# A change to a kernel

A Trainium2 kernel in Tile for eight cores. Each change is traced through the code before it is run; then its result is given, and at the end why.

## The inputs

From the reference program:

~~~python
kernel_name = 'mk_macaron_d1_jaxref_r4_257eb4'
_drawn_inputs = setup_float32
def setup_float32(seed: int=0):
    np.random.seed(seed)
    _w = jnp.asarray
    def _L0_attn_setup():
        import jax, jax.numpy as jnp
        import numpy as np
        MASK_VAL = -1000000000.0
        D_MODEL = 256
        N_HEADS = 16
        key = jax.random.key(0)
        ks = jax.random.split(key, 7)
        b, n, d = (2, 512, D_MODEL)
        def xavier(k, shape):
            fan_in, fan_out = (shape[1], shape[0])
            lim = float(np.sqrt(6.0 / (fan_in + fan_out)))
            return jax.random.uniform(k, shape, jnp.float32, -lim, lim)
        return {'x': jax.random.normal(ks[0], (b, n, d), jnp.float32), 'Wq': xavier(ks[1], (d, d)), 'bq': jnp.zeros((d,), jnp.float32), 'Wkv': xavier(ks[2], (2 * d, d)), 'bkv': jnp.zeros((2 * d,), jnp.float32), 'Wo': xavier(ks[3], (d, d)), 'bo': jnp.zeros((d,), jnp.float32)}
    _L0_attn_in = _L0_attn_setup()
    def _L0_ffn_setup():
        import jax, jax.numpy as jnp
        import numpy as np
        CAPACITY_FACTOR = 1.25
        key = jax.random.key(0)
        ks = jax.random.split(key, 6)
        B, S, H, E = (4, 1024, 256, 8)
        scale = 1.0 / np.sqrt(H)
        return {'tokens': jax.random.normal(ks[0], (B, S, H), dtype=jnp.float32), 'gate_w': jax.random.normal(ks[1], (E, H), dtype=jnp.float32) * scale, 'w1': jax.random.normal(ks[2], (E, H, H), dtype=jnp.float32) * scale, 'b1': jax.random.normal(ks[3], (E, H), dtype=jnp.float32) * 0.01, 'w2': jax.random.normal(ks[4], (E, H, H), dtype=jnp.float32) * scale, 'b2': jax.random.normal(ks[5], (E, H), dtype=jnp.float32) * 0.01}
    _L0_ffn_in = _L0_ffn_setup()
    _d = {'L0_attn_x': _L0_attn_in['x'], 'L0_attn_Wq': _L0_attn_in['Wq'], 'L0_attn_bq': _L0_attn_in['bq'], 'L0_attn_Wkv': _L0_attn_in['Wkv'], 'L0_attn_bkv': _L0_attn_in['bkv'], 'L0_attn_Wo': _L0_attn_in['Wo'], 'L0_attn_bo': _L0_attn_in['bo'], 'L0_ffn_gate_w': _L0_ffn_in['gate_w'], 'L0_ffn_w1': _L0_ffn_in['w1'], 'L0_ffn_b1': _L0_ffn_in['b1'], 'L0_ffn_w2': _L0_ffn_in['w2'], 'L0_ffn_b2': _L0_ffn_in['b2']}
    _x0 = _d['L0_attn_x']
    _d['L0_attn_x'] = jax.random.normal(jax.random.fold_in(jax.random.key(0), 1), (8, 1024, 256), dtype=_x0.dtype)
    del _x0
    return _d
def setup_float32(seed=0):
    import zlib
    import numpy as np
    out = dict(_drawn_inputs(seed))
    spreads = {'L0_attn_bq': (0.0, 0.8), 'L0_attn_bkv': (0.0, 0.1), 'L0_attn_bo': (0.0, 0.1)}
    factors = {}
    for name, (base, spread) in spreads.items():
        noise = np.random.default_rng([zlib.crc32(name.encode()), seed]).standard_normal(out[name].shape)
        drawn = base * np.exp(spread * noise) if base else spread * noise
        out[name] = jnp.asarray(drawn.astype(out[name].dtype))
    for name, factor in factors.items():
        out[name] = (out[name] * factor).astype(out[name].dtype)
    return out
def setup_inputs():
    return {k: jnp.asarray(v).astype(jnp.bfloat16) for k, v in setup_float32(0).items()}
~~~

## The kernel

This version passes the check below.

~~~python
from concourse import mybir, bass
from concourse.masks import make_identity
BF = mybir.dt.bfloat16
F32 = mybir.dt.float32
I32 = mybir.dt.int32
AF = mybir.ActivationFunctionType
ALU = mybir.AluOpType
AX = mybir.AxisListType
RANKS = [list(range(8))]
EPS = 1e-5
CAP = 1280.0
def input_shard_spec():
    return {"L0_attn_x": (("core_a", "core_b", "hbm"), None, None)}
class K:
    pass
CHUNKS = [[0, 1], [2, 3], [4, 5], [6, 7]]
CH = {t: (c, i) for c, ts in enumerate(CHUNKS) for i, t in enumerate(ts)}
def load_all(k):
    nc, c = k.nc, k.const
    ins = k.ins
    k.xs = [c.tile([128, len(ts), 256], BF, name=f"xs{i}") for i, ts in enumerate(CHUNKS)]
    k.wq = c.tile([128, 2, 256], BF, name="wq")
    k.wk = c.tile([128, 2, 256], BF, name="wk")
    k.wv = c.tile([128, 2, 256], BF, name="wv")
    k.wo = c.tile([128, 2, 256], BF, name="wo")
    k.gate = c.tile([8, 256], BF, name="gate")
    k.brow = c.tile([1, 4, 256], BF, name="brow")
    warm = c.tile([1, 2], F32, name="warm")
    nc.vector.memset(warm[:], 0.0)
    k.wkv_in = ins["L0_attn_Wkv"][:, :].rearrange("(o p) i -> p o i", p=128)
    nc.scalar.dma_start(out=k.wq[:], in_=ins["L0_attn_Wq"][:, :].rearrange("(o p) i -> p o i", p=128))
    load_x(k, 0)
    nc.sync.dma_start(out=k.wk[:], in_=k.wkv_in[:, 0:2])
    nc.scalar.dma_start(out=k.brow[:, 0, :], in_=ins["L0_attn_bq"][None, :])
    nc.sync.dma_start(out=k.brow[:, 1:3, :], in_=ins["L0_attn_bkv"][None, :].rearrange("o (a d) -> o a d", a=2))
    nc.scalar.activation(warm[:], warm[:], AF.Exp)
    load_x(k, 1)
    nc.sync.dma_start(out=k.wv[:], in_=k.wkv_in[:, 2:4])
    load_x(k, 2)
    nc.sync.dma_start(out=k.wo[:], in_=ins["L0_attn_Wo"][:, :].rearrange("(o p) i -> p o i", p=128))
    load_x(k, 3)
    nc.sync.dma_start(out=k.gate[:], in_=ins["L0_ffn_gate_w"][:, :])
    nc.sync.dma_start(out=k.brow[:, 3, :], in_=ins["L0_attn_bo"][None, :])
def load_x(k, c):
    a, b = 128 * CHUNKS[c][0], 128 * CHUNKS[c][-1] + 128
    k.nc.sync.dma_start(out=k.xs[c][:], in_=k.ins["L0_attn_x"][0, a:b, :].rearrange("(t p) d -> p t d", p=128))
def constants(k):
    nc, c = k.nc, k.const
    k.zer = c.tile([128, 512], BF, name="zer")
    nc.vector.memset(k.zer[:], 0.0)
    k.ident = c.tile([128, 128], BF, name="ident")
    make_identity(nc, k.ident[:])
    k.hsel = c.tile([128, 8], BF, name="hsel")
    nc.gpsimd.memset(k.hsel[:], 1.0)
    nc.gpsimd.affine_select(out=k.hsel[:], in_=k.hsel[:], compare_op=ALU.is_ge, fill=0.0, base=0, pattern=[[-16, 8]], channel_multiplier=1)
    nc.gpsimd.affine_select(out=k.hsel[:], in_=k.hsel[:], compare_op=ALU.is_ge, fill=0.0, base=15, pattern=[[16, 8]], channel_multiplier=-1)
    k.mhalf = c.tile([128, 2], F32, name="mhalf")
    nc.vector.memset(k.mhalf[:], -0.5)
    k.ones = c.tile([128, 256], BF, name="ones")
    nc.vector.memset(k.ones[:], 1.0)
    k.fail = c.tile([128, 4], BF, name="fail")
    nc.vector.memset(k.fail[:], 0.0)
    k.cm1 = c.tile([128, 8], F32, name="cm1")
    k.cm2 = c.tile([128, 8], F32, name="cm2")
    nc.vector.memset(k.cm1[:], 0.0)
    nc.vector.memset(k.cm2[:], 0.0)
    k.rstd = {}
    k.l1s = c.tile([128, 8, 8], F32, name="l1s")
    for n, w in (("wqT", 256), ("wkT", 256), ("wvT", 256), ("woT", 264), ("wgl", 8)):
        setattr(k, n, c.tile([128, 2, w], BF, name=n))
def masks(k):
    nc, c = k.nc, k.const
    k.mask = c.tile([128, 2, 64], BF, name="mask")
    nc.gpsimd.memset(k.mask[:], 1.0)
    for p0 in (0, 64):
        nc.gpsimd.affine_select(out=k.mask[p0:p0 + 64], in_=k.mask[p0:p0 + 64],
                                compare_op=ALU.is_ge, fill=0.0, base=0, pattern=[[0, 2], [1, 64]], channel_multiplier=-1)
def diag_tiles(k):
    k.pd = [k.pq.tile([128, 4, 256], BF, name=f"pd{i}") for i in range(8)]
    for p in k.pd:
        k.nc.gpsimd.memset(p[:, :, 0:64], 0.0)
def v_consts(k, i):
    nc = k.nc
    ts = CHUNKS[i]
    v = named(k, [128, len(ts), 16, 17], f"v{i}")
    nc.gpsimd.memset(v[:, :, :, 16], 1.0)
    for h in range(2):
        vz = named(k, [128, len(ts), 8, 2, 17], f"vz{i}{h}")
        nc.gpsimd.memset(vz[64:128, :, :, 0, :], 0.0)
        nc.gpsimd.memset(vz[0:64, :, :, 1, :], 0.0)
def norm_weights(k):
    k.hsel2 = k.const.tile([128, 8], BF, name="hsel2")
    k.nc.gpsimd.tensor_scalar(out=k.hsel2[:], in0=k.hsel[:], scalar1=10.25, scalar2=None, op0=ALU.mult)
def block_mask(k):
    nc, c = k.nc, k.const
    k.bm = c.tile([128, 8, 128], BF, name="bm")
    nc.vector.tensor_copy(k.bm[:], k.hsel[:].unsqueeze(2).to_broadcast([128, 8, 128]))
def named(k, shape, name):
    if name not in k.names:
        k.names[name] = k.const.tile(shape, BF, name=name)
    return k.names[name]
def psA(k, shape=None, dtype=F32):
    return psS(k, (128, 2, 512 if dtype == F32 else 1024), dtype)[:, 0, :]
def psB(k, dtype=F32):
    return k.pB.tile([128, 512 if dtype == F32 else 1024], dtype, name="B", tag="B")
def psC(k):
    return k.pC.tile([128, 512], F32, name="C", tag="C")
def psS(k, shape=(128, 2, 512), dtype=F32):
    return k.pS.tile(list(shape), dtype, name="S", tag="S")
def weights_T(k, src, dst, ps):
    nc = k.nc
    for db in range(2):
        for ob in range(2):
            nc.tensor.transpose(ps[:, db * 256 + ob * 128: db * 256 + ob * 128 + 128], src[:, ob, db * 128:db * 128 + 128], k.ident[:])
    nc.scalar.copy(dst[:].rearrange("p d o -> p (d o)"), ps[:, 0:512])
def weights_rest(k):
    nc, c = k.nc, k.const
    gf = c.tile([8, 256], F32, name="gf")
    gm = c.tile([8, 1], F32, name="gm")
    nc.vector.tensor_reduce(out=gm[:], in_=k.gate[:], op=ALU.add, axis=AX.X)
    nc.vector.tensor_scalar(out=gm[:], in0=gm[:], scalar1=1.0 / 256.0, scalar2=None, op0=ALU.mult)
    nc.vector.tensor_scalar(out=gf[:], in0=k.gate[:], scalar1=gm[:, 0:1], scalar2=None, op0=ALU.subtract)
    ghl = c.tile([8, 2, 256], BF, name="ghl")
    nc.vector.tensor_copy(ghl[:, 0, :], gf[:])
    nc.vector.tensor_sub(ghl[:, 1, :], gf[:], ghl[:, 0, :])
    k.ghl = ghl
def weights_gate(k):
    nc, c, ghl = k.nc, k.const, k.ghl
    pg = psB(k, BF)
    for i in range(2):
        for db in range(2):
            nc.tensor.transpose(pg[:, (i * 2 + db) * 8:(i * 2 + db) * 8 + 8], ghl[:, i, db * 128:db * 128 + 128], k.ident[0:8, 0:8])
    k.gT = c.tile([128, 2, 2, 8], BF, name="gT")
    nc.vector.tensor_copy(k.gT[:].rearrange("p a b e -> p (a b e)"), pg[:, 0:32])
def weights_out_T(k):
    ps = psB(k, BF)
    for fb in range(2):
        for ob in range(2):
            k.nc.tensor.transpose(ps[:, fb * 256 + ob * 128: fb * 256 + ob * 128 + 128],
                                  k.wo[:, ob, fb * 128:fb * 128 + 128], k.ident[:])
    return ps
def weights_out2(k):
    nc, c = k.nc, k.const
    pw = psB(k)
    for fb in range(2):
        n = 0
        for ob in range(2):
            for i in range(2):
                nc.tensor.matmul(pw[:, fb * 8:fb * 8 + 8], k.wo[:, ob, fb * 128:fb * 128 + 128], k.gT[:, i, ob, :],
                                 start=(n == 0), stop=(n == 3))
                n += 1
    for i in range(2):
        for b in range(2):
            nc.tensor.matmul(pw[:, 16 + i * 2 + b:17 + i * 2 + b], k.brow[:, 2 + i, b * 128:b * 128 + 128], k.ones[0:1, 0:1],
                             start=True, stop=True)
    wgf = c.tile([128, 2, 8], F32, name="wgf")
    bcol = k.bcol = c.tile([128, 4], BF, name="bcol")
    nc.vector.tensor_copy(wgf[:].rearrange("p a e -> p (a e)"), pw[:, 0:16])
    nc.vector.tensor_copy(bcol[:], pw[:, 16:20])
    nc.vector.tensor_copy(k.woT[:, :, 256:264], wgf[:])
    nc.vector.tensor_sub(k.wgl[:], wgf[:], k.woT[:, :, 256:264])
def weights_out3(k):
    nc, c = k.nc, k.const
    bcol = k.bcol
    pc = psB(k)
    nc.tensor.matmul(pc[0:1, 0:256], k.ones[0:1, 0:1], k.brow[:, 3, :], start=True, stop=False)
    nc.tensor.matmul(pc[0:1, 256:264], bcol[:, 2:3], k.gT[:, 0, 0, :], start=False, stop=False)
    nc.tensor.matmul(pc[0:1, 256:264], bcol[:, 3:4], k.gT[:, 0, 1, :], start=False, stop=False)
    nc.tensor.matmul(pc[0:1, 256:264], bcol[:, 2:3], k.gT[:, 1, 0, :], start=False, stop=False)
    nc.tensor.matmul(pc[0:1, 256:264], bcol[:, 3:4], k.gT[:, 1, 1, :], start=False, stop=False)
    for fb in range(2):
        nc.tensor.matmul(pc[0:1, 256:264], bcol[:, fb:fb + 1], k.wgl[:, fb, :], start=False, stop=False)
        nc.tensor.matmul(pc[0:1, 0:264], bcol[:, fb:fb + 1], k.woT[:, fb, :], start=False, stop=(fb == 1))
    cf = c.tile([1, 264], F32, name="cf")
    k.crow = c.tile([1, 2, 264], BF, name="crow")
    nc.vector.tensor_copy(cf[:], pc[0:1, 0:264])
    nc.gpsimd.tensor_copy(k.crow[:, 0, :], cf[:])
    nc.gpsimd.tensor_tensor(out=k.crow[:, 1, :], in0=cf[:], in1=k.crow[:, 0, :], op=ALU.subtract)
def weights_out4(k):
    nc, c = k.nc, k.const
    pb = psB(k)
    nc.tensor.matmul(pb[:, 0:264], k.ones[0:1, 0:128], k.crow[:, 0, :], start=True, stop=False)
    nc.tensor.matmul(pb[:, 0:264], k.ones[0:1, 0:128], k.crow[:, 1, :], start=False, stop=True)
    k.cb = c.tile([128, 264], F32, name="cb")
    nc.vector.tensor_copy(k.cb[:], pb[:, 0:264])
def ln_stats(k, c):
    nc, w = k.nc, k.work
    n = len(CHUNKS[c])
    xs = k.xs[c]
    mv = k.const.tile([128, n, 2], F32, name=f"mv{c}")
    ve = k.const.tile([128, n], F32, name=f"ve{c}")
    st = w.tile([128, n, 6], F32, name="st")
    for t in range(n):
        nc.vector.bn_stats(out=st[:, t, :], in_=xs[:, t, :])
    for t in range(n):
        nc.vector.bn_aggr(out=mv[:, t, :], in_=st[:, t, :])
    nc.vector.tensor_scalar(out=ve[:], in0=mv[:, :, 1], scalar1=EPS, scalar2=None, op0=ALU.add)
    rstd = k.const.tile([128, n], F32, name=f"rstd{c}")
    k.rstd[c] = rstd
    nc.gpsimd.tensor_tensor(out=rstd[:], in0=ve[:], in1=k.mhalf[:, 0:n], op=ALU.pow)
    k.mv[c], k.ve[c] = mv, ve
def ln_apply(k, c, eng=None):
    n = len(CHUNKS[c])
    xs, mv = k.xs[c], k.mv[c]
    xn = k.const.tile([128, n, 256], BF, name=f"xn{c}")
    for t in range(n):
        (eng or k.nc.vector).tensor_scalar(out=xn[:, t, :], in0=xs[:, t, :], scalar1=mv[:, t, 0:1], scalar2=k.rstd[c][:, t:t + 1],
                                           op0=ALU.subtract, op1=ALU.mult)
    k.xn[c] = xn
def xn_transpose_mm(k, c, px):
    n = len(CHUNKS[c])
    for t in range(n):
        for db in range(2):
            k.nc.tensor.transpose(px[:, db * 128 * n + t * 128:db * 128 * n + t * 128 + 128], k.xn[c][:, t, db * 128:db * 128 + 128], k.ident[:])
def xn_copy(k, c, px, act=False):
    n = len(CHUNKS[c])
    xT = k.const.tile([128, 2, 128 * n], BF, name=f"xT{c}")
    (k.nc.scalar.copy if act else k.nc.vector.tensor_copy)(xT[:], px[:, 0:256 * n].rearrange("p (d n) -> p d n", d=2))
    k.xT[c] = xT
def xn_transpose(k, c, px):
    xn_transpose_mm(k, c, px)
    xn_copy(k, c, px)
def qk_bias(k, c, which, ps):
    m = 128 * len(CHUNKS[c])
    for g in range(2):
        k.nc.tensor.matmul(ps[:, g * m:g * m + m], k.brow[:, which, 128 * g:128 * g + 128], k.ones[0:1, 0:m],
                           start=(g == 0), stop=False, skip_group_check=True)
def qk_mm(k, c, which, ps, bias=False):
    m = 128 * len(CHUNKS[c])
    wT = (k.wqT, k.wkT)[which]
    for g in range(2):
        for db in range(2):
            k.nc.tensor.matmul(ps[:, g * m:g * m + m], wT[:, db, 128 * g:128 * g + 128], k.xT[c][:, db, :], start=(not bias and db == 0),
                               stop=(db == 1), skip_group_check=True)
def bias_cols(k, ps):
    for i in range(4):
        k.nc.tensor.matmul(ps[:, i:i + 1], k.brow[:, i // 2, 128 * (i % 2):128 * (i % 2) + 128], k.ones[0:1, 0:1], start=True, stop=True)
    k.bqk = k.const.tile([128, 4], F32, name="bqk")
    k.nc.vector.tensor_copy(k.bqk[:], ps[:, 0:4])
def qk_evac(k, c, which, ps, act=False):
    m = 128 * len(CHUNKS[c])
    dst = named(k, [128, 2, m], f"{'qk'[which]}T{c}")
    (k.qT, k.kT)[which][c] = dst
    src = ps[:, 0:2 * m].rearrange("p (g n) -> p g n", g=2)
    if act:
        k.nc.scalar.copy(dst[:], src)
    else:
        k.nc.vector.tensor_tensor(out=dst[:], in0=src, in1=k.bqk[:, 2 * which:2 * which + 2].unsqueeze(2).to_broadcast([128, 2, m]), op=ALU.add)
def qk_part(k, c, which, ps):
    qk_mm(k, c, which, ps)
    qk_evac(k, c, which, ps)
def qb_piece(k, t, g, eng):
    c, i = CH[t]
    qb = named(k, [128, 2, 8, 128], f"qB{t}")
    eng.tensor_tensor(out=qb[:, g], in0=k.qT[c][:, g, 128 * i:128 * i + 128].unsqueeze(1).to_broadcast([128, 8, 128]),
                      in1=k.bm[:], op=ALU.mult)
    k.qB[t] = qb
def make_qb(k, t, mask, engs):
    c, i = CH[t]
    qb = named(k, [128, 2, 8, 128], f"qB{t}")
    for g in range(2):
        engs[g].tensor_tensor(out=qb[:, g], in0=k.qT[c][:, g, 128 * i:128 * i + 128].unsqueeze(1).to_broadcast([128, 8, 128]),
                              in1=mask[:], op=ALU.mult)
    k.qB[t] = qb
def v_mm(k, c, t, ps):
    for db in range(2):
        k.nc.tensor.matmul(ps[:, 0:256], k.xT[c][:, db, t * 128:t * 128 + 128], k.wvT[:, db, :], start=(db == 0), stop=(db == 1))
def v_tile(k, c, t):
    ps = psB(k)
    v_mm(k, c, t, ps)
    v_evac(k, c, t, ps)
def v_evac(k, c, t, ps, act=False):
    nc = k.nc
    n = len(CHUNKS[c])
    v = named(k, [128, n, 16, 17], f"v{c}")
    k.v[c] = v
    (nc.scalar.copy if act else nc.vector.tensor_copy)(v[:, t, :, 0:16], ps[:, 0:256].rearrange("p (h j) -> p h j", j=16))
    z0, z1 = [named(k, [128, n, 8, 2, 17], f"vz{c}{h}") for h in range(2)]
    k.vz[c] = (z0, z1)
    nc.gpsimd.tensor_copy(z0[0:64, t, :, 0, :], v[0:64, t, 0:16:2, :])
    nc.gpsimd.tensor_copy(z1[64:128, t, :, 1, :], v[64:128, t, 1:16:2, :])
    nc.sync.dma_start(out=z0[64:128, t, :, 1, :], in_=v[0:64, t, 1:16:2, :])
    nc.sync.dma_start(out=z1[0:64, t, :, 0, :], in_=v[64:128, t, 0:16:2, :])
def gate1(k, c):
    nc, w = k.nc, k.work
    xT = k.xT[c]
    ps = psB(k)
    ts = CHUNKS[c]
    std = w.tile([128, 2], F32, name="std")
    nc.vector.tensor_mul(std[:, 0:len(ts)], k.ve[c][:], k.rstd[c][:])
    for t in range(len(ts)):
        m = 0
        for db in range(2):
            for i in range(2):
                nc.tensor.matmul(ps[:, 8 * t:8 * t + 8], xT[:, db, t * 128:t * 128 + 128], k.gT[:, i, db, :],
                                 start=(m == 0), stop=(m == 3))
                m += 1
    lg = w.tile([128, 2, 8], F32, name="lg")
    nc.vector.tensor_copy(lg[:].rearrange("p t e -> p (t e)"), ps[:, 0:16])
    m8 = w.tile([128, 2, 8], F32, name="m8")
    for t in range(2):
        nc.vector.max(out=m8[:, t, :], in_=lg[:, t, :])
    for t in range(2):
        nc.vector.tensor_scalar(out=k.l1s[:, ts[t], :], in0=lg[:, t, :], scalar1=std[:, t:t + 1], scalar2=None, op0=ALU.mult)
        nc.vector.scalar_tensor_tensor(out=k.cm1[:], in0=lg[:, t, :], scalar=m8[:, t, 1:2], in1=k.cm1[:], op0=ALU.is_ge, op1=ALU.add)
def keep_warm(k, ps, n):
    for _ in range(n):
        k.nc.tensor.matmul(ps, k.zer[:, 0:128], k.zer[:, 0:ps.shape[1]], start=True, stop=True)
def make_sets():
    sets = []
    for t in range(8):
        kinds = [("full", kt) for kt in range(t)]
        kinds.insert((0, 1, 1, 2, 3, 4, 5, 3)[t], ("diag", t))
        if t == 7:
            sets += [(t, kind, g, kt) for g in range(2) for kind, kt in kinds]
        else:
            sets += [(t, kind, g, kt) for kind, kt in kinds for g in range(2)]
    return sets
def scores_mm(k, t, kind, g, kt, S=None):
    nc = k.nc
    if S is None:
        S = psS(k)
    c, i = CH[kt]
    ks = k.kT[c][:, g, 128 * i:128 * i + 128]
    if kind == "full":
        for b in range(2):
            nc.tensor.matmul(S[:, b, :], ks, k.qB[t][:, g, 4 * b:4 * b + 4].rearrange("p h n -> p (h n)"), start=True, stop=True)
        return S
    qv = k.qB[t][:, g].rearrange("p (b a s) n -> p b a s n", a=2, s=2)
    Sv = S[:].rearrange("p b (a n) -> p b a n", a=2)
    for b in range(2):
        for h in range(2):
            for s in range(2):
                a0, a1 = (128, 256) if h == 0 else (64, 128)
                nc.tensor.matmul(Sv[64 * s:64 * s + 64, b, :, a0:a1], ks[:, 64 * h:64 * h + 64], qv[:, b, :, s, 64 * h:128],
                                 start=True, stop=True)
    return S
def scores_exp(k, t, kind, g, kt, S):
    nc = k.nc
    if kind == "full":
        P = k.pp.tile([128, 2, 512], BF, name="P", tag="P")
        o, i = P[:], S[:]
    else:
        P = k.pd[(2 * t + g) % 8]
        o, i = P[:, :, 64:256], S[:].rearrange("p b (a n) -> p (b a) n", a=2)[:, :, 64:256]
    nc.scalar.activation(o, i, AF.Exp, scale=k.scale.get(t, 0.25))
    return P
def diag_mask(k, P):
    pv = P[:, :, 64:192]
    k.nc.vector.tensor_tensor(out=pv, in0=pv, in1=k.mask[:].rearrange("p a n -> p (a n)").unsqueeze(1).to_broadcast([128, 4, 128]),
                              op=ALU.mult)
def get_acc(k, t):
    if t not in k.acc:
        k.acc[t] = psC(k)
    return k.acc[t]
def emit_pv(k, t, kind, g, kt, P):
    nc = k.nc
    fresh = t not in k.acc
    acc = get_acc(k, t)
    c, i = CH[kt]
    v = k.v[c][:, i]
    def mm(out, lhsT, rhs, start=False):
        nc.tensor.matmul(out, lhsT, rhs, start=start, stop=False, skip_group_check=True)
    if kind == "full":
        for j in range(8):
            h = 8 * g + j
            mm(acc[:, 17 * h:17 * h + 17], P[:, j // 4, 128 * (j % 4):128 * (j % 4) + 128], v[:, h, :], start=(fresh and j == 0))
    else:
        z0, z1 = [z[:, i] for z in k.vz[c]]
        for j in range(4):
            q = 4 * g + j
            for h in range(2):
                mm(acc[:, 34 * q:34 * q + 34], P[:, j, 128 - 128 * h:256 - 128 * h],
                   (z0, z1)[h][:, q].rearrange("p s j -> p (s j)"), start=(fresh and h == j == 0))
def finish_norm(k, t, acc=None, gs=(0, 1)):
    nc, w = k.nc, k.work
    if acc is None:
        acc = k.acc.pop(t) if 1 in gs else k.acc[t]
    a, b = 8 * gs[0], 8 * gs[-1] + 8
    av = acc[:, 0:272].rearrange("p (h j) -> p h j", h=16)
    rs = w.tile([128, 16], F32, name="rs")
    nc.vector.reciprocal(rs[:, a:b], av[:, a:b, 16])
    on = named(k, [128, 256], f"on{t}")
    nc.vector.tensor_tensor(out=on[:, 16 * a:16 * b].rearrange("p (h j) -> p h j", j=16), in0=av[:, a:b, 0:16],
                            in1=rs[:, a:b].unsqueeze(2).to_broadcast([128, b - a, 16]), op=ALU.mult)
    k.on[t] = on
def norm_mm(k, c, sq, ps):
    nc = k.nc
    m = 0
    for i in range(2):
        for which in range(2):
            for g in range(2):
                nc.tensor.matmul(ps[:, 8 * m:8 * m + 8], sq[:, which, g, 128 * i:128 * i + 128], (k.hsel, k.hsel2)[which][:],
                                 start=True, stop=True)
                m += 1
    junk = k.work.tile([128, 64], BF, name="junk")
    nc.vector.tensor_scalar(out=junk[:], in0=ps[:, 0:64], scalar1=1024.0, scalar2=None, op0=ALU.is_gt, op1=ALU.max,
                            accum_out=k.fail[:, c:c + 1])
def norm_scale(k, c, ps, one):
    nc = k.nc
    for i in range(c + 1):
        nc.tensor.matmul(ps[:, 64:65], k.ones[:, 0:128], k.fail[:, i:i + 1], start=(i == 0), stop=(i == c))
    s = k.const.tile([128, 1], F32, name=f"scale{c}")
    nc.vector.tensor_scalar(out=s[:], in0=ps[:, 64:65], scalar1=0.0, scalar2=one, op0=ALU.is_le, op1=ALU.mult)
    return s
def scale_q(k, c, ps):
    s = norm_scale(k, c, ps, 1.0)
    k.nc.vector.tensor_scalar(out=k.qT[c][:], in0=k.qT[c][:], scalar1=s[:, 0:1], scalar2=None, op0=ALU.mult)
def squares(k, c):
    sq = k.work.tile([128, 2, 2, 256], BF, name="sq")
    for which, src in enumerate((k.qT[c], k.kT[c])):
        k.nc.vector.tensor_tensor(out=sq[:, which], in0=src[:], in1=src[:], op=ALU.mult)
    return sq
def flag_exchange(k):
    nc, w, cc = k.nc, k.work, k.cc
    cat = w.tile([128, 16], BF, name="cat")
    anyf = w.tile([128, 1], F32, name="anyf")
    nc.vector.tensor_reduce(out=anyf[:], in_=k.fail[:], op=ALU.max, axis=AX.X)
    nc.vector.scalar_tensor_tensor(out=cat[:, 0:8], in0=anyf[:].to_broadcast([128, 8]), scalar=-32768.0, in1=k.cm1[:],
                                   op0=ALU.mult, op1=ALU.add)
    nc.vector.tensor_copy(cat[:, 8:16], k.cm2[:])
    ps = psB(k)
    nc.tensor.matmul(ps[:, 0:16], k.ones[:, 0:128], cat[:], start=True, stop=True)
    mine = w.tile([128, 16], F32, name="mine")
    nc.vector.tensor_copy(mine[:], ps[:, 0:16])
    inc = cc.remote_dma_broadcast_einops(k.call[:], mine[:], remote_sem=cc.sems[8], repeat="R p f -> S p R f")
    cc.wait_inc(cc.sems[8], inc, acquire=[k.call[:]])
def flag_value(k):
    nc, w = k.nc, k.work
    k.tot = k.const.tile([1, 16], F32, name="tot")
    k.le = k.const.tile([1, 2, 8], I32, name="le")
    k.fi = k.const.tile([1, 4], I32, name="fi")
    nc.vector.tensor_reduce(out=k.tot[:], in_=k.call[0:1].rearrange("p r e -> p e r"), op=ALU.add, axis=AX.X)
    nc.vector.tensor_scalar(out=k.le[:].rearrange("p a e -> p (a e)"), in0=k.tot[:], scalar1=CAP, scalar2=None, op0=ALU.is_le)
    nc.vector.tensor_reduce(out=k.fi[:, 0:1], in_=k.le[:].rearrange("p a e -> p (a e)"), op=ALU.max, axis=AX.X)
    nc.vector.tensor_reduce(out=k.fi[:, 1:2], in_=k.le[:, 0, :], op=ALU.max, axis=AX.X)
    return nc.values_load(k.fi[0:1, 0:1])
def slow_path(k):
    nc, tc, ins = k.nc, k.tc, k.ins
    with tc.sbuf_pool(name="sc", bufs=1) as sc, tc.sbuf_pool(name="sw", bufs=1) as sw:
        k.sc, k.sw = sc, sw
        k.identf = sc.tile([128, 128], F32, name="identf")
        nc.gpsimd.tensor_copy(k.identf[:], k.ident[:])
        slow_weights(k)
        x = k.x = sc.tile([128, 8, 256], F32, name="x0")
        k.xTb = sc.tile([128, 2, 1024], BF, name="xTb")
        for t in range(8):
            nc.gpsimd.tensor_copy(x[:, t, :], k.xo[t][:])
        hard = nc.values_load(k.fi[0:1, 1:2], min_val=0, max_val=1)
        with tc.If(hard > 0):
            for t in range(8):
                c, i = CH[t]
                nc.gpsimd.tensor_copy(x[:, t, :], k.xs[c][:, i, :])
        with tc.For_i(0, 2, hint_engines=()) as layer:
            with tc.If(layer + hard > 0):
                slow_moe(k)
            with tc.If(hard > layer):
                slow_attention(k)
        xf = sc.tile([128, 8 * 256], BF, name="xf")
        nc.gpsimd.tensor_copy(xf[:], x[:].rearrange("p t d -> p (t d)"))
        with tc.collective(replica_groups=RANKS, shared_outs=[b[:] for b in k.ball], sems=8) as cc:
            for t in range(8):
                ball = k.ball[t]
                inc = cc.remote_dma_broadcast_einops(ball[:], xf[:, 256 * t:256 * t + 256], remote_sem=cc.sems[t],
                                                     repeat="R p f -> S p R f")
                cc.wait_inc(cc.sems[t], inc, acquire=[ball[:]])
                nc.sync.dma_start(out=k.out[:, t * 128:t * 128 + 128, :].rearrange("r p d -> p r d"), in_=ball[:])
def slow_weights(k):
    nc, sc, sw, ins = k.nc, k.sc, k.sw, k.ins
    b1 = sc.tile([8, 256], BF, name="b1")
    nc.sync.dma_start(out=b1[:], in_=ins["L0_ffn_b1"][:, :])
    pg = psA(k, (128, 1024), BF)
    for db in range(2):
        nc.tensor.transpose(pg[:, 8 * db:8 * db + 8], b1[:, db * 128:db * 128 + 128], k.ident[0:8, 0:8])
    k.b1T = sc.tile([128, 2, 8], F32, name="b1T")
    nc.vector.tensor_copy(k.b1T[:].rearrange("p a e -> p (a e)"), pg[:, 0:16])
    k.gTf = sc.tile([128, 2, 8], F32, name="gTf")
    nc.gpsimd.tensor_tensor(out=k.gTf[:], in0=k.gT[:, 0], in1=k.gT[:, 1], op=ALU.add)
def slow_ln(k, xt):
    nc, sw = k.nc, k.sw
    st = sw.tile([128, 6], F32, name="sst")
    mv = sw.tile([128, 2], F32, name="smv")
    rs = sw.tile([128, 2], F32, name="srs")
    xn = sw.tile([128, 256], F32, name="sxn")
    nc.vector.bn_stats(out=st[:], in_=xt)
    nc.vector.bn_aggr(out=mv[:], in_=st[:])
    nc.vector.tensor_scalar(out=rs[:, 0:1], in0=mv[:, 1:2], scalar1=EPS, scalar2=None, op0=ALU.add)
    nc.gpsimd.tensor_tensor(out=rs[:, 1:2], in0=rs[:, 0:1], in1=k.mhalf[:, 0:1], op=ALU.pow)
    nc.vector.tensor_scalar(out=xn[:], in0=xt, scalar1=mv[:, 0:1], scalar2=rs[:, 1:2], op0=ALU.subtract, op1=ALU.mult)
    ps = psA(k)
    for db in range(2):
        nc.tensor.transpose(ps[:, db * 128:db * 128 + 128], xn[:, db * 128:db * 128 + 128], k.identf[:])
    return ps[:, 0:256].rearrange("p (d n) -> p d n", d=2)
def tile_of(x, t):
    return x[:, bass.ds(t, 1), :].rearrange("p o d -> p (o d)")
def slow_moe(k):
    nc, tc, sc, sw, x = k.nc, k.tc, k.sc, k.sw, k.x
    pr = sc.tile([128, 8, 8], F32, name="pr")
    cm = sc.tile([128, 8], F32, name="scm")
    nc.gpsimd.memset(cm[:], 0.0)
    with tc.For_i(0, 8, iteration_sync="reg_based") as t:
        src = slow_ln(k, tile_of(x, t))
        xf = sw.tile([128, 2, 128], F32, name="xTf")
        nc.vector.tensor_copy(xf[:], src)
        nc.gpsimd.tensor_copy(k.xTb[:, :, bass.ds(t * 128, 128)], xf[:])
        ps = psA(k)
        for db in range(2):
            nc.tensor.matmul(ps[:, 0:8], xf[:, db, :], k.gTf[:, db, :], start=(db == 0), stop=(db == 1))
        lg = sw.tile([128, 8], F32, name="slg")
        m8 = sw.tile([128, 8], F32, name="sm8")
        ex = sw.tile([128, 8], F32, name="sex")
        s = sw.tile([128, 4], F32, name="ssum")
        nc.vector.tensor_copy(lg[:], ps[:, 0:8])
        nc.vector.max(out=m8[:], in_=lg[:])
        nc.vector.tensor_scalar(out=s[:, 0:1], in0=m8[:, 0:1], scalar1=-1.0, scalar2=None, op0=ALU.mult)
        nc.scalar.activation(ex[:], lg[:], AF.Exp, bias=s[:, 0:1])
        nc.vector.tensor_reduce(out=s[:, 1:2], in_=ex[:], op=ALU.add, axis=AX.X)
        nc.vector.reciprocal(s[:, 2:3], s[:, 1:2])
        nc.vector.tensor_scalar(out=s[:, 3:4], in0=s[:, 2:3], scalar1=0.5, scalar2=None, op0=ALU.mult)
        top = sw.tile([128, 8], F32, name="stop")
        nc.vector.tensor_scalar(out=top[:], in0=lg[:], scalar1=m8[:, 1:2], scalar2=None, op0=ALU.is_ge)
        nc.vector.tensor_add(cm[:], cm[:], top[:])
        nc.vector.scalar_tensor_tensor(out=tile_of(pr, t), in0=ex[:], scalar=s[:, 3:4], in1=top[:], op0=ALU.mult, op1=ALU.mult)
    cb = sw.tile([128, 8], BF, name="scb")
    nc.vector.tensor_copy(cb[:], cm[:])
    ps = psA(k)
    nc.tensor.matmul(ps[:, 0:8], k.ones[:, 0:128], cb[:], start=True, stop=True)
    mine = sc.tile([128, 8], F32, name="smine")
    every = sc.tile([128, 8, 8], F32, name="every")
    nc.vector.tensor_copy(mine[:], ps[:, 0:8])
    with tc.collective(replica_groups=RANKS, shared_outs=[every[:]], sems=1) as cc:
        inc = cc.remote_dma_broadcast_einops(every[:], mine[:], remote_sem=cc.sems[0], repeat="R p f -> S p R f")
        cc.wait_inc(cc.sems[0], inc, acquire=[every[:]])
    keep = sc.tile([128, 8], F32, name="skeep")
    nc.vector.tensor_reduce(out=keep[:], in_=every[:].rearrange("p r e -> p e r"), op=ALU.add, axis=AX.X)
    nc.vector.tensor_scalar(out=keep[:], in0=keep[:], scalar1=CAP, scalar2=None, op0=ALU.is_le)
    nc.vector.tensor_tensor(out=pr[:], in0=pr[:], in1=keep[:].unsqueeze(1).to_broadcast([128, 8, 8]), op=ALU.mult)
    kept = sc.tile([1, 8], I32, name="skept")
    nc.vector.tensor_copy(kept[:], keep[0:1, :])
    with tc.For_i(0, 8, hint_engines=()) as e:
        on = nc.values_load(kept[0:1, bass.ds(e, 1)], min_val=0, max_val=1)
        with tc.If(on > 0):
            slow_expert(k, pr, e)
def slow_expert(k, pr, e):
    nc, sw, x = k.nc, k.sw, k.x
    wT = sw.tile([128, 2, 2, 256], BF, name="wT")
    for layer, name in enumerate(("L0_ffn_w1", "L0_ffn_w2")):
        raw = sw.tile([128, 2, 256], BF, name=f"raw{layer}")
        nc.sync.dma_start(out=raw[:], in_=k.ins[name][bass.ds(e, 1)].rearrange("a (o p) i -> p (a o) i", p=128))
        ps = psA(k, (128, 1024), BF)
        for ib in range(2):
            for ob in range(2):
                nc.tensor.transpose(ps[:, ib * 256 + ob * 128:ib * 256 + ob * 128 + 128], raw[:, ob, ib * 128:ib * 128 + 128], k.ident[:])
        nc.vector.tensor_copy(wT[:, layer], ps[:, 0:512].rearrange("p (i o) -> p i o", i=2))
    b2 = sw.tile([128, 256], BF, name="b2")
    nc.sync.dma_start(out=b2[:], in_=k.ins["L0_ffn_b2"][bass.ds(e, 1), :].to_broadcast([128, 256]))
    bb = sw.tile([128, 8, 256], F32, name="bb")
    nc.gpsimd.tensor_tensor(out=bb[:], in0=b2[:].unsqueeze(1).to_broadcast([128, 8, 256]),
                            in1=pr[:, :, bass.ds(e, 1)].to_broadcast([128, 8, 256]), op=ALU.mult)
    nc.gpsimd.tensor_tensor(out=x[:], in0=x[:], in1=bb[:], op=ALU.add)
    for half in range(2):
        hT = sw.tile([128, 2, 512], BF, name="hT")
        for fb in range(2):
            ps = psA(k)
            for db in range(2):
                nc.tensor.matmul(ps[:], wT[:, 0, db, fb * 128:fb * 128 + 128], k.xTb[:, db, half * 512:half * 512 + 512],
                                 start=(db == 0), stop=(db == 1))
            hb = sw.tile([128, 512], F32, name="hb")
            u = sw.tile([128, 512], F32, name="hu")
            nc.vector.tensor_scalar(out=hb[:], in0=ps[:], scalar1=k.b1T[:, fb, bass.ds(e, 1)], scalar2=None, op0=ALU.add)
            nc.vector.tensor_scalar(out=u[:], in0=hb[:], scalar1=-1.0, scalar2=80.0, op0=ALU.mult, op1=ALU.min)
            nc.scalar.activation(u[:], u[:], AF.Exp)
            nc.vector.tensor_scalar(out=u[:], in0=u[:], scalar1=1.0, scalar2=None, op0=ALU.add)
            nc.vector.reciprocal(u[:], u[:])
            nc.vector.tensor_tensor(out=hT[:, fb, :], in0=hb[:], in1=u[:], op=ALU.mult)
        for i in range(4):
            t = 4 * half + i
            ps = psA(k)
            for fb in range(2):
                nc.tensor.matmul(ps[:, 0:256], hT[:, fb, i * 128:i * 128 + 128], wT[:, 1, fb, :], start=(fb == 0), stop=(fb == 1))
            nc.vector.scalar_tensor_tensor(out=x[:, t, :], in0=ps[:, 0:256], scalar=pr[:, t, bass.ds(e, 1)], in1=x[:, t, :],
                                           op0=ALU.mult, op1=ALU.add)
def slow_attention(k):
    nc, tc, sc, sw, x = k.nc, k.tc, k.sc, k.sw, k.x
    big = sc.tile([128, 1920], BF, name="big")
    nc.gpsimd.memset(big[:], 0.0)
    nc.gpsimd.affine_select(out=big[:], in_=big[:], compare_op=ALU.is_ge, fill=-4e9, base=896, pattern=[[-1, 1920]],
                            channel_multiplier=1)
    hs = sc.tile([128, 2, 16], F32, name="hs")
    nc.gpsimd.memset(hs[:], 0.0)
    for g in range(2):
        nc.gpsimd.tensor_copy(hs[:, g, 8 * g:8 * g + 8], k.hsel[:])
    qk = [sc.tile([128, 2, 1024], BF, name=f"s{n}T") for n in "qk"]
    va = sc.tile([128, 8, 16, 17], BF, name="va")
    nc.gpsimd.memset(va[:, :, :, 16], 1.0)
    with tc.For_i(0, 8, iteration_sync="reg_based") as t:
        src = slow_ln(k, tile_of(x, t))
        xb = sw.tile([128, 2, 128], BF, name="xb")
        nc.vector.tensor_copy(xb[:], src)
        for which, wT in enumerate((k.wqT, k.wkT)):
            ps = psA(k)
            for g in range(2):
                for db in range(2):
                    nc.tensor.matmul(ps[:, g * 128:g * 128 + 128], wT[:, db, 128 * g:128 * g + 128], xb[:, db, :],
                                     start=(db == 0), stop=(db == 1))
            nc.vector.tensor_tensor(out=qk[which][:, :, bass.ds(t * 128, 128)], in0=ps[:, 0:256].rearrange("p (g n) -> p g n", g=2),
                                    in1=k.bqk[:, 2 * which:2 * which + 2].unsqueeze(2).to_broadcast([128, 2, 128]), op=ALU.add)
        ps = psA(k)
        for db in range(2):
            nc.tensor.matmul(ps[:, 0:256], xb[:, db, :], k.wvT[:, db, :], start=(db == 0), stop=(db == 1))
        nc.vector.tensor_copy(va[:, bass.ds(t, 1), :, 0:16].rearrange("p o h j -> p (o h) j"), ps[:, 0:256].rearrange("p (h j) -> p h j", j=16))
    with tc.For_i(0, 8, hint_engines=()) as t:
        on = sw.tile([128, 256], BF, name="son")
        with tc.For_i(0, 16, hint_engines=()) as h:
            slow_head(k, big, hs, qk, va, on, t, h)
        pt = psA(k, (128, 1024), BF)
        for fb in range(2):
            nc.tensor.transpose(pt[:, fb * 128:fb * 128 + 128], on[:, fb * 128:fb * 128 + 128], k.ident[:])
        oT = sw.tile([128, 2, 128], BF, name="soT")
        nc.vector.tensor_copy(oT[:].rearrange("p a n -> p (a n)"), pt[:, 0:256])
        pj = psA(k)
        for fb in range(2):
            nc.tensor.matmul(pj[:, 0:256], oT[:, fb, :], k.woT[:, fb, 0:256], start=(fb == 0), stop=(fb == 1))
        nc.vector.tensor_tensor(out=tile_of(x, t), in0=pj[:, 0:256], in1=tile_of(x, t), op=ALU.add)
        nc.gpsimd.tensor_tensor(out=tile_of(x, t), in0=k.cb[:, 0:256], in1=tile_of(x, t), op=ALU.add)
def slow_head(k, big, hs, qk, va, on, t, h):
    nc, sw = k.nc, k.sw
    qm = sw.tile([128, 2, 128], BF, name="qm")
    vh = sw.tile([128, 8, 17], BF, name="vh")
    nc.gpsimd.tensor_copy(vh[:], va[:, :, bass.ds(h, 1), :].rearrange("p t o j -> p t (o j)"))
    for g in range(2):
        nc.vector.tensor_scalar(out=qm[:, g, :], in0=qk[0][:, g, bass.ds(t * 128, 128)], scalar1=hs[:, g, bass.ds(h, 1)],
                                scalar2=None, op0=ALU.mult)
    S = psS(k)
    for b in range(2):
        for g in range(2):
            nc.tensor.matmul(S[:, b, :], qm[:, g, :], qk[1][:, g, 512 * b:512 * b + 512], start=(g == 0), stop=(g == 1))
    sb = sw.tile([128, 1024], F32, name="sb")
    nc.vector.tensor_tensor(out=sb[:], in0=S[:].rearrange("p b n -> p (b n)"), in1=big[:, bass.ds(896 - t * 128, 1024)], op=ALU.add)
    m = sw.tile([128, 2], F32, name="smax")
    nc.vector.tensor_reduce(out=m[:, 0:1], in_=sb[:], op=ALU.max, axis=AX.X)
    nc.vector.tensor_scalar(out=m[:, 1:2], in0=m[:, 0:1], scalar1=-0.25, scalar2=None, op0=ALU.mult)
    P = sw.tile([128, 1024], BF, name="sP")
    nc.scalar.activation(P[:], sb[:], AF.Exp, bias=m[:, 1:2], scale=0.25)
    pt = psA(k, (128, 1024), BF)
    for kt in range(8):
        nc.tensor.transpose(pt[:, kt * 128:kt * 128 + 128], P[:, kt * 128:kt * 128 + 128], k.ident[:])
    pT = sw.tile([128, 1024], BF, name="sPT")
    nc.vector.tensor_copy(pT[:], pt[:, 0:1024])
    o = psA(k)
    for kt in range(8):
        nc.tensor.matmul(o[:, 0:17], pT[:, kt * 128:kt * 128 + 128], vh[:, kt, :], start=(kt == 0), stop=(kt == 7))
    nc.vector.reciprocal(m[:, 0:1], o[:, 16:17])
    nc.vector.tensor_scalar(out=on[:, bass.ds(h * 16, 16)], in0=o[:, 0:16], scalar1=m[:, 0:1], scalar2=None, op0=ALU.mult)
def residual(k, t):
    c, i = CH[t]
    k.xcb[t] = k.work.tile([128, 256], F32, name="xcb")
    k.nc.gpsimd.tensor_tensor(out=k.xcb[t][:], in0=k.xs[c][:, i, :], in1=k.cb[:, 0:256], op=ALU.add)
    k.nc.gpsimd.tensor_tensor(out=k.l1s[:, t, :], in0=k.l1s[:, t, :], in1=k.cb[:, 256:264], op=ALU.add)
def finish_T(k, t, fbs=(0, 1)):
    nc, w = k.nc, k.work
    of = k.on[t]
    pt = psB(k, BF)
    n = len(fbs)
    for i, fb in enumerate(fbs):
        nc.tensor.transpose(pt[:, i * 128:i * 128 + 128], of[:, fb * 128:fb * 128 + 128], k.ident[:])
    oT = named(k, [128, 2, 128], f"oT{t}")
    nc.vector.tensor_copy(oT[:, fbs[0]:fbs[-1] + 1].rearrange("p a n -> p (a n)"), pt[:, 0:128 * n])
    k.oT[t] = oT
def finish_out(k, t):
    nc, w = k.nc, k.work
    oT = k.oT[t]
    pj = psB(k)
    nc.tensor.matmul(pj[:, 0:264], oT[:, 0, :], k.woT[:, 0, :], start=True, stop=False)
    for fb in range(2):
        nc.tensor.matmul(pj[:, 256:264], oT[:, fb, :], k.wgl[:, fb, :], start=False, stop=False, skip_group_check=True)
    nc.tensor.matmul(pj[:, 0:264], oT[:, 1, :], k.woT[:, 1, :], start=False, stop=True)
    xo = k.const.tile([128, 256], BF, name=f"xo{t}")
    nc.vector.tensor_tensor(out=xo[:], in0=pj[:, 0:256], in1=k.xcb[t][:], op=ALU.add)
    send_out(k, t, xo)
    count_top2(k, t, pj[:, 256:264])
def count_top2(k, t, pl):
    nc, w = k.nc, k.work
    lg = w.tile([128, 8], F32, name="lg2")
    nc.vector.tensor_tensor(out=lg[:], in0=pl, in1=k.l1s[:, t, :], op=ALU.add)
    m8 = w.tile([128, 8], F32, name="m8")
    nc.vector.max(out=m8[:], in_=lg[:])
    nc.vector.scalar_tensor_tensor(out=k.cm2[:], in0=lg[:], scalar=m8[:, 1:2], in1=k.cm2[:], op0=ALU.is_ge, op1=ALU.add)
def last_out_start(k):
    nc, t, m = k.nc, 7, 160
    c, i = CH[t]
    Sa, Sb = k.pj7 = psS(k)[:, 0, :], psS(k)[:, 0, :]
    nc.tensor.matmul(Sa[:, 0:m], k.ident[:], k.xs[c][:, i, 0:m], start=True, stop=False)
    for n in range(2):
        nc.tensor.matmul(Sa[:, 0:m], k.ones[0:1, 0:128], k.crow[:, n, 0:m], start=False, stop=False)
    nc.tensor.matmul(Sb[:, 0:264 - m], k.oT[t][:, 0, :], k.woT[:, 0, m:264], start=True, stop=False)
    nc.tensor.matmul(Sb[:, 256 - m:264 - m], k.oT[t][:, 0, :], k.wgl[:, 0, :], start=False, stop=False, skip_group_check=True)
    nc.tensor.matmul(Sa[:, 0:m], k.oT[t][:, 0, :], k.woT[:, 0, 0:m], start=False, stop=False)
def last_out(k):
    nc, w, t, m = k.nc, k.work, 7, 160
    oT, (Sa, Sb) = k.oT[t], k.pj7
    nc.tensor.matmul(Sb[:, 256 - m:264 - m], oT[:, 1, :], k.wgl[:, 1, :], start=False, stop=False, skip_group_check=True)
    nc.tensor.matmul(Sb[:, 0:264 - m], oT[:, 1, :], k.woT[:, 1, m:264], start=False, stop=True)
    nc.tensor.matmul(Sa[:, 0:m], oT[:, 1, :], k.woT[:, 1, 0:m], start=False, stop=True)
    xo = k.const.tile([128, 256], BF, name=f"xo{t}")
    nc.vector.tensor_tensor(out=xo[:, m:256], in0=Sb[:, 0:256 - m], in1=k.xcb[t][:, m:256], op=ALU.add)
    nc.scalar.copy(xo[:, 0:m], Sa[:, 0:m])
    send_out(k, t, xo, (32, 80, 128))
    count_top2(k, t, Sb[:, 256 - m:264 - m])
    flag_exchange(k)
def send_out(k, t, xo, ends=(128,)):
    nc, cc = k.nc, k.cc
    ball = k.ball[t]
    k.xo[t] = xo
    a = 0
    for i, b in enumerate(ends):
        sem = cc.sems[t if i == 0 else 8 + i]
        inc = cc.remote_dma_broadcast_einops(ball[a:b], xo[a:b], remote_sem=sem, repeat="R p f -> S p R f")
        cc.wait_inc(sem, inc, acquire=[ball[a:b]])
        (nc.sync, nc.scalar)[i % 2].dma_start(out=k.out[:, t * 128 + a:t * 128 + b, :].rearrange("r p d -> p r d"), in_=ball[a:b])
        a = b
def prologue(k, emit):
    nc = k.nc
    V, G, ACT = nc.vector, nc.gpsimd, nc.scalar
    SB = lambda: psS(k, (128, 2, 1024), BF)[:, 0, :]
    constants(k)
    warm = psC(k)
    keep_warm(k, warm[:], 5)
    ln_stats(k, 0)
    weights_T(k, k.wq, k.wqT, psS(k, (128, 2, 1024), BF)[:, 0, :])
    weights_T(k, k.wk, k.wkT, SB())
    norm_weights(k)
    block_mask(k)
    bias_cols(k, psB(k))
    ln_apply(k, 0)
    ln_stats(k, 1)
    keep_warm(k, warm[:], 3)
    xn_transpose(k, 0, SB())
    q0, k0 = psS(k)[:, 0, :], psC(k)
    weights_T(k, k.wv, k.wvT, psB(k, BF))
    qk_bias(k, 0, 0, q0)
    qk_bias(k, 0, 1, k0)
    qk_mm(k, 0, 0, q0, bias=True)
    qk_mm(k, 0, 1, k0, bias=True)
    ln_stats(k, 2)
    masks(k)
    ln_apply(k, 1)
    wo = weights_out_T(k)
    x1 = SB()
    xn_transpose_mm(k, 1, x1)
    qk_evac(k, 0, 0, q0, act=True)
    sq0 = k.work.tile([128, 2, 2, 256], BF, name="sq")
    nc.scalar.activation(sq0[:, 1].rearrange("p g n -> p (g n)"), k0[:], AF.Square)
    nc.vector.tensor_tensor(out=sq0[:, 0], in0=k.qT[0][:], in1=k.qT[0][:], op=ALU.mult)
    qk_evac(k, 0, 1, k0, act=True)
    qb_piece(k, 0, 0, V)
    qb_piece(k, 1, 1, G)
    v_consts(k, 0)
    xn_copy(k, 1, x1, act=True)
    nc.scalar.copy(k.woT[:, :, 0:256], wo[:, 0:512].rearrange("p (f o) -> p f o", f=2))
    nps = psS(k)[:, 0, :]
    norm_mm(k, 0, sq0, nps)
    diag_tiles(k)
    v_consts(k, 1)
    S = scores_mm(k, *k.sets[0])
    qb_piece(k, 0, 1, V)
    s = norm_scale(k, 0, nps, 0.25)
    k.scale[0] = k.scale[1] = s[:, 0:1]
    k.pend[0] = scores_exp(k, *k.sets[0], S)
    q1 = psB(k)
    qk_mm(k, 1, 0, q1)
    emit(1)
    qb_piece(k, 1, 0, V)
    k1 = psC(k)
    qk_mm(k, 1, 1, k1)
    emit(2)
    qk_evac(k, 1, 0, q1)
    qk_evac(k, 1, 1, k1)
    emit(3)
    sq1 = squares(k, 1)
    v0 = psC(k)
    for t in range(2):
        v_mm(k, 0, t, v0[:, 256 * t:256 * t + 256])
    nps = psB(k)
    norm_mm(k, 1, sq1, nps)
    emit(4)
    ln_apply(k, 2)
    scale_q(k, 1, nps)
    qb_piece(k, 2, 0, V)
    xn_transpose(k, 2, psB(k, BF))
    emit(5)
    for t in range(2):
        v_evac(k, 0, t, v0[:, 256 * t:256 * t + 256], act=True)
    qb_piece(k, 2, 1, V)
    qb_piece(k, 3, 0, G)
    qb_piece(k, 3, 1, G)
def attention(k):
    nc = k.nc
    V, G, ACT = nc.vector, nc.gpsimd, nc.scalar
    k.sets = sets = make_sets()
    jobs = {}
    def emit(i):
        k.pend[i] = scores_exp(k, *sets[i], scores_mm(k, *sets[i]))
    def at(i, f, *a, **kw):
        jobs.setdefault(i, []).append(lambda: f(*a, **kw))
    late, masks = {}, {}
    def after(i, f, *a):
        late.setdefault(i, []).append(lambda: f(*a))
    diags = [i for i, s in enumerate(sets) if s[1] == "diag"]
    for n, i in enumerate(diags):
        masks.setdefault(max(i + 4, (6, 7, 9, 10)[n] if n < 4 else 0), []).append(i)
    def project(c, ln, xt, q, kk, n1, n2, qb):
        st = {}
        if xt:
            at(ln, ln_apply, k, c)
            at(xt, lambda: xn_transpose(k, c, psB(k, BF)))
        at(q, lambda: qk_part(k, c, 0, psB(k)))
        def kp():
            qk_part(k, c, 1, psC(k) if c == 2 else psB(k))
        at(kk, kp)
        def sq():
            st["sq"] = squares(k, c)
        at(kk, sq)
        def norm():
            st["ps"] = psB(k)
            norm_mm(k, c, st["sq"], st["ps"])
        (after if c == 2 else at)(n1, norm)
        (after if c == 2 else at)(n2, lambda: scale_q(k, c, st["ps"]))
        a, b = CHUNKS[c]
        after(qb, qb_piece, k, a, 0, V)
        after(qb + 1, qb_piece, k, a, 1, V)
        at(qb, qb_piece, k, b, 0, G)
        at(qb, qb_piece, k, b, 1, G)
    at(12, v_consts, k, 2)
    at(24, v_consts, k, 3)
    at(14, ln_stats, k, 3)
    project(2, 0, 0, 8, 9, 12, 13, 14)
    after(10, v_tile, k, 1, 0)
    after(11, v_tile, k, 1, 1)
    after(16, v_tile, k, 2, 0)
    after(18, v_tile, k, 2, 1)
    project(3, 17, 21, 23, 25, 28, 29, 30)
    at(35, v_tile, k, 3, 0)
    at(37, v_tile, k, 3, 1)
    for i, f in ((22, weights_rest), (26, weights_gate), (33, weights_out2), (36, weights_out3), (39, weights_out4)):
        at(i, f, k)
    for c, i in enumerate((38, 41, 43, 45)):
        at(i, gate1, k, c)
    for t in range(7):
        o = 47 + 3 * t
        at(o, residual, k, t)
        at(o, finish_T, k, t)
        at(o + 1, finish_out, k, t)
    at(62, residual, k, 7)
    prologue(k, emit)
    todo = list(range(len(sets)))
    last = {t: max(n for n, s in enumerate(sets) if s[0] == t) for t in range(8)}
    wait = False
    for i in range(6, 84):
        for j in masks.get(i, ()):
            diag_mask(k, k.pend[j])
        for f in jobs.get(i, ()):
            f()
        if i < len(sets):
            emit(i)
        for f in late.get(i, ()):
            f()
        n = 0 if wait else 2
        wait = False
        for _ in range(n):
            if todo and i >= max(10 if todo[0] < 6 else 13, todo[0] + (3 if sets[todo[0]][1] == "full" else 5)):
                j = todo.pop(0)
                t, kind, g, kt = sets[j]
                emit_pv(k, t, kind, g, kt, k.pend.pop(j))
                if t == 7 and j == last[7] - 8:
                    finish_norm(k, t, None, (0,))
                    jobs.setdefault(i + 2, []).append(lambda: finish_T(k, 7, (0,)))
                elif t == 7 and j == last[7]:
                    finish_norm(k, t, None, (1,))
                    last_out_start(k)
                    finish_T(k, t, (1,))
                    last_out(k)
                elif j == last[t]:
                    finish_norm(k, t)
                    wait = t < 7
                    break
def kernel(tc, ins, outs):
    nc = tc.nc
    k = K()
    k.nc, k.tc, k.ins, k.out = nc, tc, ins, outs[0]
    k.names, k.xo, k.mv, k.vz, k.pend = {}, {}, {}, {}, {}
    k.qB, k.kT, k.acc, k.xT, k.xn, k.ve, k.v, k.on, k.oT, k.qT, k.scale, k.xcb = [{} for _ in range(12)]
    ET = mybir.EngineType
    with tc.sbuf_pool(name="const", bufs=1) as k.const, tc.sbuf_pool(name="work", bufs=3) as k.work, \
            tc.psum_pool(name="pS", bufs=3) as k.pS, tc.psum_pool(name="pB", bufs=1) as k.pB, \
            tc.psum_pool(name="pC", bufs=1) as k.pC:
        load_all(k)
        k.ball = [k.const.tile([128, 8, 256], BF, name=f"ball{t}") for t in range(8)]
        k.call = k.const.tile([128, 8, 16], F32, name="call")
        with tc.sbuf_pool(name="pp", bufs=14) as k.pp, tc.sbuf_pool(name="pq", bufs=1) as k.pq, \
                tc.collective(replica_groups=RANKS, shared_outs=[b[:] for b in k.ball] + [k.call[:]], sems=11) as k.cc:
            with tc.manual_schedule(engines={ET.PE, ET.Activation, ET.DVE, ET.Pool}):
                attention(k)
            flag = flag_value(k)
        with tc.If(flag < 1, preferred_fallthrough_block=True) as quick:
            pass
        with quick.Else():
            slow_path(k)
~~~

## The check

Each version is built for the chip and then run in the instruction-level simulator with its race detector on. The run must end, and the outputs must be finite and agree with the reference within bounds. A version can fail by a data race, a semaphore race, a deadlock, NaN or inf, wrong values, a read of memory that it has not written, or a refusal by the build. The simulator fills memory that was never written with NaN and refuses most reads of bytes that still belong to an earlier tile. Tile gives a tile its slot at its first write; tiles of one tag take their slots in the order in which the code first writes them, while other ready work may be reordered; a deadlock over slots is found when the kernel is built.

## Change 1, to the kernel above

~~~diff
--- before.py
+++ after.py
@@ -842,12 +842,12 @@
     project(3, 17, 21, 23, 25, 28, 29, 30)
     at(35, v_tile, k, 3, 0)
     at(37, v_tile, k, 3, 1)
-    for i, f in ((22, weights_rest), (26, weights_gate), (33, weights_out2), (36, weights_out3), (39, weights_out4)):
+    for i, f in ((22, weights_rest), (26, weights_gate), (41, weights_out2), (47, weights_out3), (51, weights_out4)):
         at(i, f, k)
-    for c, i in enumerate((38, 41, 43, 45)):
+    for c, i in enumerate((54, 56, 59, 62)):
         at(i, gate1, k, c)
     for t in range(7):
-        o = 47 + 3 * t
+        o = 53 + 3 * t
         at(o, residual, k, t)
         at(o, finish_T, k, t)
         at(o + 1, finish_out, k, t)
~~~

### Trace

1. The diff, in order.
   - `weights_out2`, `weights_out3` and `weights_out4` move from trips 33, 36, 39 to 41, 47, 51. They touch the one `B` slot in PSUM, `k.woT` columns 256:264, `k.wgl`, `k.bcol`, `k.crow` and `k.cb`.
   - `gate1` for chunks 0..3 moves from 38, 41, 43, 45 to 54, 56, 59, 62. It touches `B`, `std`, `lg`, `m8`, `k.l1s` and `k.cm1`.
   - The base of the output jobs moves from `47 + 3 * t` to `53 + 3 * t`. They touch `xcb`, `k.l1s`, `B`, `oT{t}`, `xo{t}` and the sends. `at(62, residual, k, 7)` stays.

2. Weights chain. `weights_rest` at 22 sets `k.ghl`, and `weights_gate` at 26 writes `k.gT`. `weights_out2` at 41 reads `k.gT` and sets `k.bcol`, `k.wgl` and the last columns of `k.woT`. `weights_out3` at 47 reads these and writes `k.crow`. `weights_out4` at 51 reads `k.crow` and writes `k.cb` through `nc.vector.tensor_copy(k.cb[:], pb[:, 0:264])`. The first `residual` comes at 53, after `k.cb`, and the first `finish_out` at 54, after `k.wgl`. The chain keeps its order.

3. New times of the output jobs. `o` is 53, 56, 59, 62, 65, 68, 71 for t = 0..6, and `finish_out` runs at 54, 57, 60, 63, 66, 69, 72. The loop `range(6, 84)` reaches all of them. `on6` comes from `finish_norm` after set 55, whose scores are emitted at trip 55; `finish_T(6)` is at 71, and the queue of PV work, two per trip less the waits, has passed set 55 by then.

4. Does each `residual(t)` find its `l1s[:, t, :]` written? `gate1(c)` writes it by `nc.vector.tensor_scalar(out=k.l1s[:, ts[t], :], in0=lg[:, t, :], ...)` for tiles 2c and 2c+1. `residual` reads and rewrites it in place: `k.nc.gpsimd.tensor_tensor(out=k.l1s[:, t, :], in0=k.l1s[:, t, :], in1=k.cb[:, 256:264], op=ALU.add)`.
   - t = 0: `residual` at 53, `gate1(0)` at 54. The reader comes first.
   - t = 1: 56 against 54, in order.
   - t = 2 and 3: 59 and 62 against `gate1(1)` at 56, in order.
   - t = 4 and 5: 65 and 68 against 59, in order.
   - t = 6: 71 against 62, in order. t = 7: both at 62; the `gate1` loop registers its job before `at(62, residual, k, 7)`, so in order.

5. Does anything else write `l1s[:, 0, :]` before trip 53? `constants` only allocates: `k.l1s = c.tile([128, 8, 8], F32, name="l1s")`. The memsets beside it go to `cm1` and `cm2`. The only writers are `gate1` and `residual`. At trip 53 no `gate1` has been traced, so no column of the tile has been written. Tile takes dependencies from the traced order, so the Pool add comes before the DVE write of trip 54, which must wait for it as a later writer. No schedule turns this around. The add reads 32 bytes per partition that nobody wrote.

6. Where would that value go? At 54 the list holds `gate1(0)` and then `finish_out(0)`. `gate1(0)` overwrites `l1s[:, 0, :]` from `lg` and `std`, without the add of `k.cb[:, 256:264]`. `count_top2` therefore reads a finite value that lacks the constant. The NaN stays in the intermediate column and never reaches `xo0`; the lasting effect would be slightly wrong second-layer counts. The unwritten read itself remains.

7. Slots of `xcb`, `bufs=3`. The order of first writes is now 0, 1, 2, 3, 7, 4, 5, 6. `xcb` 7 is held until `last_out`, which comes no earlier than trip 74, after set 71. Must `residual(6)` at 71 wait for it? By 71 `finish_out(4)` at 66 and `finish_out(5)` at 69 have released two slots, so with slots from a free pool 6 gets one. Only a strict ring would give 6 the slot of 7; the printed lines do not show that.

8. PSUM tag `B` has one slot. Each job writes it and evacuates it before the next job asks for it: `gate1` by the copy to `lg`, `finish_T` by the copy to `oT`, `finish_out` through `count_top2`. `flag_exchange` still follows `gate1(3)` at 62, so `k.cm1` is complete.

9. Weighing: the read of step 5 is certain on every schedule and is met at trip 53. The `xcb` slot question is only possible. The forecast is a read of memory never written, in `residual(k, 0)`; a report of it as NaN on the way is the nearest alternative.

Verdict before the run: it reads memory that it has not written, or goes out of bounds (chance of passing: 3 in 100).

### Result

The version read memory that it had not written, or went out of bounds.

~~~text
concourse.bass_interp.WorkerFailure: Worker process crashed during simulation: 1 (exit code 1), 2 (exit code 1), 3 (exit code 1), 4 (exit code 1), 5 (exit code 1), 6 (exit code 1), 7 (exit code 1), 8 (exit code 1)
Worker 1 raised RuntimeError: Attempt to read data for sbuf tensor l1s_175 (id: 34) accessed memory that's uninitialized
(The other workers' errors are in this exception's `raised`, and on stderr.)
~~~

## Trying a fix

Steps 4 and 5 found it: `l1s_175` in the message is `k.l1s`, whose column 0 `residual(k, 0)` adds to at trip 53 while `gate1(k, 0)` stands at 54. The repair puts that job ahead of trip 53; the later chunks already precede their readers.

~~~diff
--- before.py
+++ after.py
@@ -845,5 +845,5 @@
     for i, f in ((22, weights_rest), (26, weights_gate), (41, weights_out2), (47, weights_out3), (51, weights_out4)):
         at(i, f, k)
-    for c, i in enumerate((54, 56, 59, 62)):
+    for c, i in enumerate((52, 56, 59, 62)):
         at(i, gate1, k, c)
     for t in range(7):
~~~

At trip 52 `gate1(k, 0)` writes columns 0 and 1 of `k.l1s` before their adds at 53 and 56. `weights_out4` has released `B` at 51, and no other job stands at 52. The order of the `xcb` writes is untouched, and the failing version was built with it, so a slot deadlock there is unlikely. A fault in the later sends could have been hidden by this early one, but their order is unchanged. A pass is expected. Chance of passing: 94 in 100.

The patched version passed the check.

The run confirms that `gate1(k, 0)` at trip 52 supplies what `residual(k, 0)` reads at 53; the patched version was not run on a chip. The patch cures the fault. It gives up two trips of delay for chunk 0 and keeps every other move of the change. Trip 53 should serve too, since the `gate1` loop registers its job before `residual`; that was not run.

## Why change 1 failed

The rule that decides comes from the code's trip numbers: work traced at an earlier trip is the earlier access, and a write traced later must follow it, so it cannot supply its value. In the passing kernel `gate1(0)` at 38 precedes `residual(k, 0)` at 47.

On a chip (not run), the stale sum is overwritten at 54, but tile 0's logits then lack `k.cb[:, 256:264]` in `count_top2`. The second-layer counts can be wrong; whether that flips the flag is not shown.

The trace in hindsight. The forecast was right, and by the real cause: step 5 decided it, with step 4's comparison of 53 against 54; both hold.

Step 3 asserted the PV progress without running the loop; the passing kernel's `finish_T` for tile 6 at trip 65, with the same PV loop, supports it. Step 7 left the `xcb` slot order open; the patched version keeps base 53 and `at(62, residual, k, 7)`, hence the order 0, 1, 2, 3, 7, 4, 5, 6, and it builds and passes. Step 6's loss of the constant was not observed in a run.

To carry over. When jobs in a trip-numbered schedule are moved, compare the trip of every reader with that of its producer for each tile, the first tile above all: an in-place add traced before its producer reads unwritten bytes, and its sum is then overwritten.
